# A change to a kernel

A Trainium2 kernel in raw Bass. Each change is traced through the code before it is run; then its result is given, and at the end why.

## The inputs

From the reference program:

~~~python
kernel_name = 'mk_xattn_seq_d2_seqx_r4_96f1b7'
~~~

The reference program's inputs, by name, type and shape:

~~~text
x: float32 [8, 256, 256]
ctx_1024: float32 [8, 256, 256]
L0_xattn_mmha_wq: float32 [256, 256]
L0_xattn_mmha_wq_b: float32 [256]
L0_xattn_mmha_wk: float32 [256, 256]
L0_xattn_mmha_wk_b: float32 [256]
L0_xattn_mmha_wv: float32 [256, 256]
L0_xattn_mmha_wv_b: float32 [256]
L0_xattn_mmha_wo: float32 [256, 256]
L0_xattn_mmha_wo_b: float32 [256]
L0_xattn_mha_wq: float32 [256, 256]
L0_xattn_mha_wq_b: float32 [256]
L0_xattn_mha_wk: float32 [256, 256]
L0_xattn_mha_wk_b: float32 [256]
L0_xattn_mha_wv: float32 [256, 256]
L0_xattn_mha_wv_b: float32 [256]
L0_xattn_mha_wo: float32 [256, 256]
L0_xattn_mha_wo_b: float32 [256]
L0_xattn_ln1_g: float32 [256]
L0_xattn_ln1_b: float32 [256]
L0_xattn_ln2_g: float32 [256]
L0_xattn_ln2_b: float32 [256]
L0_xattn_ln3_g: float32 [256]
L0_xattn_ln3_b: float32 [256]
L0_xattn_ffn_w1: float32 [256, 1024]
L0_xattn_ffn_b1: float32 [1024]
L0_xattn_ffn_w2: float32 [1024, 256]
L0_xattn_ffn_b2: float32 [256]
L1_xattn_sa_wq: float32 [256, 256]
L1_xattn_sa_bq: float32 [256]
L1_xattn_sa_wk: float32 [256, 256]
L1_xattn_sa_bk: float32 [256]
L1_xattn_sa_wv: float32 [256, 256]
L1_xattn_sa_bv: float32 [256]
L1_xattn_sa_wo: float32 [256, 256]
L1_xattn_sa_bo: float32 [256]
L1_xattn_ca_wq: float32 [256, 256]
L1_xattn_ca_bq: float32 [256]
L1_xattn_ca_wk: float32 [256, 256]
L1_xattn_ca_bk: float32 [256]
L1_xattn_ca_wv: float32 [256, 256]
L1_xattn_ca_bv: float32 [256]
L1_xattn_ca_wo: float32 [256, 256]
L1_xattn_ca_bo: float32 [256]
L1_xattn_ln1_g: float32 [256]
L1_xattn_ln1_b: float32 [256]
L1_xattn_ln2_g: float32 [256]
L1_xattn_ln2_b: float32 [256]
L1_xattn_ln3_g: float32 [256]
L1_xattn_ln3_b: float32 [256]
L1_xattn_router_w: float32 [256, 8]
L1_xattn_router_b: float32 [8]
L1_xattn_e_w1: float32 [8, 256, 1024]
L1_xattn_e_b1: float32 [8, 1024]
L1_xattn_e_w2: float32 [8, 1024, 256]
L1_xattn_e_b2: float32 [8, 256]
~~~

## The kernel

This version passes the check below. Parts that the changes do not touch are left out, as marked.

~~~python
from contextlib import ExitStack
import numpy as np
import concourse.bass as bass
from concourse import mybir
F32 = mybir.dt.float32
F32R = mybir.dt.float32r
BF16 = mybir.dt.bfloat16
U32 = mybir.dt.uint32
I32 = mybir.dt.int32
ALU = mybir.AluOpType
ACT = mybir.ActivationFunctionType
AX_X = mybir.AxisListType.X
P = 128
B, S, D = 8, 256, 256
H, DK = 16, 16
FF, E = 1024, 8
TILES = S // P
KC = D // P
FC = FF // P
HPC = H // KC
LANES = 4
TURNS = B // LANES
CALLS = 4
NCALL = CALLS * LANES
ALL_TILES = B * TILES
# ... lines 26 to 28 left out
GROUP = 256
GT = GROUP // P
TOP = 2
REGION = 2 * B * S
EXPERT_TILES = REGION // GROUP
SLOT_TILES = (TOP * B * S + E * (GROUP - 1)) // GROUP
assert SLOT_TILES % 2 == 1
# ... lines 36 to 41 stand in the diff
       "vector": {"max": 0.5, "q": 1.7, "k": 1.7, "wo": 1.2, "down": 2, "turn": 0.5, "out": 0.6, "ln": 1.3, "apply": 3, "router": 0.5},
       "gpsimd": {"T": 1, "ln": 1.4},
       "sync": {"ctx": 2, "q": 2, "k": 2, "shift": 1, "store": 1}}
MAX_PACE = 0.75
CAUSAL = (True, False, True, False)
def plan_slot(s):
    steps = []
    if 0 <= s - 3 < NCALL:
        c, lane = divmod(s - 3, LANES)
        steps += [(0.9, "weigh", lane, (c, 3)), (1.3, "out", lane, (c, 1)), (2.5, "turn", lane, c), (3.5, "out_T", lane, c), (5, "wo", lane, c)]
        if c == 1:
            steps += [(5.5, "ln", lane, FFN), (5.5, "apply", lane, FFN), (9.2, "T", lane, FFN)]
            steps += [(10.2 + j, "up", lane, j) for j in range(FC // 2)]
# ... lines 55 to 61 stand in the diff
            steps += [(1, "ctx", lane, 0)]
        if s == 0:
            steps += [(0, "ln", lane, c), (0, "apply", lane, c)]
        steps += [(1.5, "T", lane, c), (4, "q", lane, c), (6.5, "k", lane, c), (9, "v", lane, c)]
    if s + 1 < NCALL and (s + 1) // LANES != 2:
        c, lane = divmod(s + 1, LANES)
        steps += [(5.5, "ln", lane, c), (5.5, "apply", lane, c)]
    if 0 <= s - 1 < NCALL:
        c, lane = divmod(s - 1, LANES)
        steps += [(MAX_PACE * h, "max", lane, (c, h)) for h in range(H)]
        steps += [(MAX_PACE * H + 1.4, "shift", lane, c)]
    if 0 <= s - 2 < NCALL:
        c, lane = divmod(s - 2, LANES)
        steps += [(h + 0.1, "head", lane, (c, h)) for h in range(H)]
        steps += [(4 * g + 5.6, "weigh", lane, (c, g)) for g in range(3)]
        steps += [(10.7, "out", lane, (c, 0))]
# ... lines 78 to 81 left out
    for _, kind, lane, arg in STEPS:
# ... lines 83 to 86 left out
WORK_BANKS = 2
FREE_AT_FIRST = 1
USES = {"ctx": 1, "T": 1, "q": 1, "k": 1, "v": 1, "shift": 1, "turn": 2, "out_T": 1, "wo": 1, "up": 1, "down": 1, "final_T": 1, "router": 1, "rank": 1}
def count_work():
    uses, n = {}, 0
    for _, kind, lane, arg in STEPS:
# ... lines 93 to 96 left out
WORK, WORK_TOTAL, WORK_PER_BANK = count_work()
def build(nc, t, out):
    with ExitStack() as ctx:
        def sb(name, shape, dt=F32):
            return ctx.enter_context(nc.sbuf_tensor(name, shape, dt))
        x_rows = nc.dram_tensor("x_rows", [B, S, D], F32).ap()
        slots_x = nc.dram_tensor("slots_x", [X_TILES * GROUP, D], F32).ap()
        ident = sb("ident", [P, P])
        minus_half = sb("minus_half", [P, TILES])
        eps = sb("eps", [P, TILES])
# ... lines 107 to 115 stand in the diff
        def ring(n, name, shape, dt=F32):
            return [sb(f"{name}{i}", shape, dt) for i in range(n)]
        def psum(name):
            return ctx.enter_context(nc.psum_tensor(name, [P, 512], F32))
        def sem(name):
            return ctx.enter_context(nc.semaphore(name))
        wq = [sb(f"wq{c}", [P, KC, D]) for c in range(CALLS)]
        wk = [sb(f"wk{c}", [P, KC, D]) for c in range(CALLS)]
        wv = [sb(f"wv{c}", [P, KC, D]) for c in range(CALLS)]
        wo = [sb(f"wo{c}", [P, KC, D]) for c in range(CALLS)]
        w1 = sb("w1", [P, KC, FF])
        w2 = sb("w2", [P, FC, D])
# ... lines 128 to 136 left out
        post = {3: "L1_xattn_ln1", FINAL: "L1_xattn_ln2"}
        gain = {k: sb(f"gain_{k}", [P, D]) for k in post}
        shift = {k: sb(f"shift_{k}", [P, D]) for k in post}
# ... lines 140 to 142 left out
        x = ring(LANES, "x", [P, TILES, D])
        cT = ring(LANES, "cT", [P, KC, S])
        q_stack = ring(3, "q_stack", [P, HPC, S], F32R)
        k_stack = ring(3, "k_stack", [P, HPC, S], F32R)
        v = ring(3, "v", [P, TILES, H, 2 * DK])
        ctx_in = ring(2, "ctx_in", [P, TILES, D])
        h = ring(2, "h", [P, TILES, D])
# ... lines 150 to 156 stand in the diff
        before = sb("before", [P, P], BF16)
        ones = sb("ones", [P, P], BF16)
        logits = sb("logits", [P, TILES, E])
        ordered = sb("ordered", [P, TILES, E])
        index = sb("index", [P, TILES, E], U32)
        index_f = sb("index_f", [P, TILES, TOP])
        chosen = [sb(f"chosen{i}", [P, TILES, E]) for i in range(TOP)]
        both = sb("both", [P, TILES * E], BF16)
# ... lines 165 to 170 stand in the diff
        probs = ring(8, "probs", [P, TILES * S])
        inv_sum = sb("inv_sum", [P, TILES, H])
        o = sb("o", [P, TILES, D])
        oT = sb("oT", [P, KC, S])
        hidden = sb("hidden", [P, FC, S])
# ... lines 176 to 179 left out
        centred = sb("centred", [P, TILES, D])
        raw_q = [hidden[:, 2 * c:2 * c + 2, :] for c in range(CALLS)]
# ... lines 182 to 192 left out
        x_in = [sem(f"x_in{i}") for i in range(LANES)]
        ctx_loaded = [sem(f"ctx_loaded{i}") for i in range(2)]
        work_full = sem("work_full")
        work_free = [sem(f"work_free{i}") for i in range(WORK_BANKS)]
# ... lines 197 to 210 left out
        s1_free = [sem(f"s1_free{i}") for i in range(2)]
        s2_full = sem("s2_full")
        probs_ready = sem("probs_ready")
        weighed = [sem(f"weighed{i}") for i in range(2)]
        u_ready = [sem(f"u_ready{i}") for i in range(2)]
# ... lines 216 to 219 left out
        hidden_ready = sem("hidden_ready")
        final_T_ready = sem("final_T_ready")
        both_ready = sem("both_ready")
# ... lines 223 to 228 stand in the diff
            return it * TOTAL[kind] + PLACE[kind, lane, arg] + 1
        def filled(it, kind, lane, arg, j=0):
            return it * WORK_TOTAL + WORK[kind, lane, arg, j][0] + 1
        def bank(kind, lane, arg, j=0):
            return work[WORK[kind, lane, arg, j][1]]
        def freed(kind, lane, arg, j=0):
            return work_free[WORK[kind, lane, arg, j][1]]
        def bank_uses(it, kind, lane, arg, j=0):
            _, b, k = WORK[kind, lane, arg, j]
            return it * WORK_PER_BANK[b] + k + FREE_AT_FIRST
        def call(it, n):
            return it * NCALL + n
        def run(it, step, lag):
            own = [(at + lag.get(kind, 0), kind, lane, arg) for at, kind, lane, arg in STEPS if kind in step]
            for _, kind, lane, arg in sorted(own, key=lambda one: one[0]):
                step[kind](it, lane, arg)
        def exps_done(it, n, hd):
            return call(it, n) * H + hd + 1 + len(s2)
# ... lines 247 to 252 stand in the diff
        FIRST_ROWS = CALL_ROWS + 2
        REST_ROWS = (CALLS - 1) * CALL_ROWS + 2 + 2 * (len(pre) - 1) + 2 * len(post) + 2
        block = ctx.enter_context(nc.Block())
        @block.sync
        def _(sp):
            def rows_of(src, it, lane):
                return src.rearrange("b (t p) d -> p (b t) d", p=P)[:, bass.ds((it * LANES + lane) * TILES, TILES), :]
            def load_x(it, lane):
                sp.dma_start(x[lane][:], rows_of(t["x"], it, lane)).then_inc(x_in[lane], 16)
            def load_context(it, lane):
                sp.dma_start(ctx_in[lane % 2][:], rows_of(t["ctx_1024"], it, lane)).then_inc(ctx_loaded[lane % 2], 16)
            load_x(0, 0)
            load_context(0, 0)
            for c in range(CALLS):
                for w, key in ((raw_q, "q"), (raw_k, "k"), (wv, "v"), (wo, "o")):
                    sp.dma_start(w[c][:], t[layers[c].format(key)].rearrange("(k p) n -> p k n", p=P)).then_inc(loaded[c], 16)
# ... lines 269 to 276 stand in the diff
            sp.dma_start(slots_x[E * REGION:E * REGION + GROUP, :].rearrange("(g p) d -> p g d", p=P), zeros[:].unsqueeze(1).to_broadcast([P, GT, D])).then_inc(zeroed, 16)
            def stack_q(it, lane, c):
                buf = (c * LANES + lane) % 3
                sp.wait_ge(q_hi_ready, nth(it, "q", lane, c))
                for half in range(KC):
                    for row in (0, 2 * DK):
                        at = half * 64 + row
                        sp.dma_start(q_stack[buf][at:at + DK].bitcast(F32), q_hi[:, half, :].bitcast(F32)).then_inc(stacked[buf], 16)
                rows = q_stack[buf][3 * DK:3 * DK + 65:64].bitcast(F32)
                sp.dma_start(rows, zeros[0:2].unsqueeze(1).to_broadcast([2, HPC, S])).then_inc(stacked[buf], 16)
                sp.wait_ge(q_lo_ready, nth(it, "q", lane, c))
                for half in range(KC):
                    at = half * 64 + DK
                    sp.dma_start(q_stack[buf][at:at + DK].bitcast(F32), q_lo[:, half, :].bitcast(F32)).then_inc(stacked[buf], 16)
            def stack_k(it, lane, c):
                buf = (c * LANES + lane) % 3
                sp.wait_ge(k_hi_ready, nth(it, "k", lane, c))
                for half in range(KC):
                    for row in (0, DK):
                        at = half * 64 + row
                        sp.dma_start(k_stack[buf][at:at + DK].bitcast(F32), k_hi[:, half, :].bitcast(F32)).then_inc(stacked[buf], 16)
                sp.wait_ge(k_lo_ready, nth(it, "k", lane, c))
                for half in range(KC):
                    at = half * 64 + 2 * DK
                    sp.dma_start(k_stack[buf][at:at + DK].bitcast(F32), k_lo[:, half, :].bitcast(F32)).then_inc(stacked[buf], 16)
            def stack_shift(it, lane, c):
                sp.wait_ge(shift_T_ready, nth(it, "shift", lane, c))
                buf = (c * LANES + lane) % 3
                rows = q_stack[buf][3 * DK:3 * DK + 65:64].bitcast(F32)
                sp.dma_start(rows, neg_max_T[:].bitcast(F32)).then_inc(shift_stacked[buf], 16)
            def next_context(it, lane, _):
                sp.wait_ge(ctx_T_ready, nth(it, "ctx", lane, 0))
                if lane < 2:
                    load_context(it, lane + 2)
                else:
                    load_context((it + 1) % TURNS, lane - 2)
# ... lines 313 to 327 stand in the diff
        def _(pool):
            pool.memset(ident[:], 0.0)
            pool.memset(minus_half[:], -0.5)
            pool.memset(eps[:], EPS)
# ... lines 332 to 334 left out
            pool.memset(zeros[:], 0.0)
            pool.memset(ones[:], 1.0)
            pool.iota(iota_e[:], pattern=[[1, E]], base=0, channel_multiplier=0, allow_small_or_imprecise_dtypes=True)
            pool.iota(next_slot[:], pattern=[[REGION, E]], base=0, channel_multiplier=0, allow_small_or_imprecise_dtypes=True)
# ... lines 339 to 342 left out
            pool.drain()
# ... lines 344 to 348 left out
            pool.drain()
            pool.sem_inc(consts, 1)
            def inverse_root(it, lane, stage):
                pool.wait_ge(var_ready, nth(it, "ln", lane, stage))
                pool.tensor_tensor(var_eps[:], mean_var[:, :, 1], eps[:], ALU.add)
                pool.drain()
                pool.tensor_tensor(rstd[:], var_eps[:], minus_half[:], ALU.pow).then_inc(rstd_ready, 1)
            pool.wait_ge(loaded_rows, 16 * FIRST_ROWS)
            def add_bias(it, lane, stage):
                if stage == 1 and lane == 0:
                    pool.wait_ge(loaded_rest, 16 * REST_ROWS)
                pool.wait_ge(work_full, filled(it, "T", lane, stage))
# ... lines 361 to 378 stand in the diff
                return bank(kind, lane, arg, j)
            def transpose_rows(dst, src):
                for k in range(KC):
                    for i in range(TILES):
                        last = pe.transpose(dst[:, k * S + i * P:k * S + (i + 1) * P], src[:, i, k * P:(k + 1) * P], ident[:])
                return last
            def ctx_T(it, lane, _):
                pe.wait_ge(ctx_loaded[lane % 2], 16 * (it * 2 + lane // 2 + 1))
                transpose_rows(take(it, "ctx", lane, 0), ctx_in[lane % 2]).then_inc(work_full, 1)
            def rows_T(it, lane, stage):
# ... lines 389 to 391 left out
                else:
                    pe.wait_ge(h_ready, nth(it, "ln", lane, stage))
                    src = x[lane] if stage == 3 else h[lane % 2]
                transpose_rows(take(it, "T", lane, stage), src).then_inc(work_full, 1)
# ... lines 396 to 401 left out
            def project_q(it, lane, c):
                pe.wait_ge(reordered, c + 1)
                pe.wait_ge(hT_ready, nth(it, "T", lane, c))
                project(it, "q", lane, c, wq, hT[lane % 2])
            def project_k(it, lane, c):
                if not CAUSAL[c]:
                    pe.wait_ge(ctx_T_ready, nth(it, "ctx", lane, 0))
# ... lines 409 to 417 left out
            def scores_for_max(it, lane, arg):
# ... lines 419 to 422 left out
                pe.wait_ge(s1_free[hd % 2], call(it, n) * (H // 2) + hd // 2 + FREE_AT_FIRST)
# ... lines 424 to 432 left out
            def shift_T(it, lane, c):
                n = c * LANES + lane
                for i in range(2):
                    pe.wait_ge(s1_free[i], (call(it, n) + 1) * (H // 2) + FREE_AT_FIRST)
# ... lines 437 to 455 left out
            def weigh_values(it, lane, arg):
                c, g = arg
                n = c * LANES + lane
                dst, at = pv[g // 2], (g % 2) * S
                if g == 0:
                    pe.wait_ge(v_ready, nth(it, "v", lane, c))
                if g % 2 == 0:
                    pe.wait_ge(u_ready[g // 2], call(it, n) + FREE_AT_FIRST)
# ... lines 464 to 470 left out
                last.then_inc(weighed[g % 2], 1)
            def turn(it, lane, c):
                n = c * LANES + lane
                for i in range(2):
                    pe.wait_ge(u_ready[i], call(it, n) + 1 + FREE_AT_FIRST)
# ... lines 476 to 480 left out
            def out_T(it, lane, c):
                pe.wait_ge(o_ready, nth(it, "turn", lane, c))
                transpose_rows(take(it, "out_T", lane, c), o).then_inc(work_full, 1)
            def out_project(it, lane, c):
                pe.wait_ge(oT_ready, nth(it, "out_T", lane, c))
                project_rows(it, "wo", lane, c, wo[c], oT, KC)
            def final_T(it, lane, stage):
                pe.wait_ge(h_ready, nth(it, "ln", lane, stage))
                transpose_rows(take(it, "final_T", lane, stage), x[lane]).then_inc(work_full, 1)
            def router(it, lane, stage):
                pe.wait_ge(final_T_ready, nth(it, "final_T", lane, stage))
# ... lines 492 to 496 left out
            def rank(it, lane, stage):
                pe.wait_ge(both_ready, nth(it, "router", lane, stage))
# ... lines 499 to 501 left out
            def up(it, lane, j):
                if j == 0:
                    pe.wait_ge(loaded_ffn, 16 * 2)
                    pe.wait_ge(hT_ready, nth(it, "T", lane, FFN))
# ... lines 506 to 511 left out
            def down(it, lane, _):
                pe.wait_ge(hidden_ready, nth(it, "up", lane, FC // 2 - 1))
# ... lines 514 to 519 left out
        def _(act):
# ... lines 521 to 538 left out
            for k, name in post.items():
                act.dma_start(gain[k][:], t[name + "_g"].partition_broadcast(P)).then_inc(loaded_rest, 16)
                act.dma_start(shift[k][:], t[name + "_b"].partition_broadcast(P)).then_inc(loaded_rest, 16)
# ... lines 542 to 547 left out
            def ctx_T(it, lane, _):
                act.wait_ge(work_full, filled(it, "ctx", lane, 0))
                act.activation(cT[lane][:].rearrange("p k s -> p (k s)"), bank("ctx", lane, 0)[:], ACT.Copy).then_inc(freed("ctx", lane, 0), 1)
                act.drain()
                act.sem_inc(ctx_T_ready, 1)
            def rows_T(it, lane, stage):
                if stage == 1 and lane == 0:
                    act.wait_ge(loaded_rest, 16 * REST_ROWS)
                act.wait_ge(work_full, filled(it, "T", lane, stage))
                for k in range(KC):
                    dst, src = hT[lane % 2][:, k, :], bank("T", lane, stage)[:, k * S:(k + 1) * S]
                    if stage in pre:
                        last = act.activation(dst, src, ACT.Identity, bias=pre_shift[stage][:, k:k + 1], scale=pre_gain[stage][:, k:k + 1])
                    else:
                        last = act.activation(dst, src, ACT.Copy)
                last.then_inc(freed("T", lane, stage), 1)
                act.drain()
                act.sem_inc(hT_ready, 1)
            def final_T(it, lane, stage):
                act.wait_ge(work_full, filled(it, "final_T", lane, stage))
# ... lines 568 to 573 stand in the diff
                    for half in range(KC):
                        last = act.activation(dst[:, half, :], bank(kind, lane, c)[:, half * S:(half + 1) * S], ACT.Identity, bias=bias[:, c, half:half + 1])
                    last.then_inc(ready, 1)
                return step
            def shift_T(it, lane, c):
                act.wait_ge(work_full, filled(it, "shift", lane, c))
                act.activation(neg_max_T[:], bank("shift", lane, c)[0:H, 0:S], ACT.Copy).then_inc(shift_T_ready, 1)
                act.drain()
                act.sem_inc(freed("shift", lane, c), 1)
            def values(it, lane, c):
                act.wait_ge(work_full, filled(it, "v", lane, c))
                act.activation(v[(c * LANES + lane) % 3][:, :, :, 0:DK], bank("v", lane, c)[:].rearrange("p (t h d) -> p t h d", t=TILES, d=DK), ACT.Copy).then_inc(freed("v", lane, c), 1)
                act.drain()
                act.sem_inc(v_ready, 1)
            def out_T(it, lane, c):
                act.wait_ge(work_full, filled(it, "out_T", lane, c))
# ... lines 590 to 592 left out
                act.drain()
                act.sem_inc(freed("out_T", lane, c), 1)
            def up(it, lane, j):
                act.wait_ge(work_full, filled(it, "up", lane, j))
                for m in range(2):
                    f = 2 * j + m
                    act.activation(hidden[:, f, :], bank("up", lane, j)[:, m * S:(m + 1) * S], ACT.Relu, bias=b1[:, f:f + 1])
                act.drain()
                act.sem_inc(freed("up", lane, j), 1)
                act.sem_inc(hidden_ready, 1)
            def exps(it, lane, arg):
                c, hd = arg
                n = c * LANES + lane
                width = S + P if CAUSAL[c] else TILES * S
                act.wait_ge(s2_full, call(it, n) * H + hd + 1)
                if hd % 4 == 0:
                    act.wait_ge(weighed[hd // 4 % 2], call(it, n) * 2 + hd // 8 + FREE_AT_FIRST)
# ... lines 610 to 616 stand in the diff
                dve.memset(k_stack[i][:].bitcast(F32), 1.0)
                dve.memset(q_stack[i][:].bitcast(F32), 0.0)
            dve.drain()
# ... lines 620 to 627 left out
            dve.drain()
            dve.wait_ge(loaded_rows, 16 * FIRST_ROWS)
            dve.wait_ge(consts, 1)
            def norm(it, lane, stage):
                if stage == 0:
                    dve.wait_ge(x_in[lane], 16 * (it + 1))
# ... lines 634 to 636 left out
                dve.drain()
                for i in range(TILES):
                    dve.bn_aggr(mean_var[:, i, :], stats[:, i, :])
                dve.drain()
                dve.sem_inc(var_ready, 1)
            def apply_norm(it, lane, stage):
                src = x[lane]
                if stage in post:
                    for i in range(TILES):
                        dve.scalar_tensor_tensor(out=centred[:, i, :], in0=src[:, i, :], scalar=mean_var[:, i, 0:1], in1=gain[stage][:], op0=ALU.subtract, op1=ALU.mult)
                    dve.drain()
                dve.wait_ge(rstd_ready, nth(it, "ln", lane, stage))
# ... lines 649 to 654 left out
                dve.drain()
            def lo_part(kind, hi, dst, bias, hi_ready, ready):
                def step(it, lane, c):
# ... lines 658 to 663 left out
                    dve.drain()
                    dve.sem_inc(ready, 1)
                    dve.sem_inc(freed(kind, lane, c), 1)
                return step
            def row_max(it, lane, arg):
# ... lines 669 to 677 left out
                last.then_inc(s1_free[hd % 2], 1)
            def copy_out(it, lane, arg):
                c, i = arg
                n = c * LANES + lane
                dve.wait_ge(weighed[1], call(it, n) * 2 + i + 1 + FREE_AT_FIRST)
                dve.tensor_copy(u[n % 2][:, 2 * i:2 * i + 2, :].rearrange("p g s -> p (g s)"), pv[i][:]).then_inc(u_ready[i], 1)
            def normalise(it, lane, c):
                for qt in range(TILES):
# ... lines 686 to 688 left out
                    dve.drain()
                    dve.tensor_tensor(o[:, qt, :].rearrange("p (h d) -> p h d", d=DK), src[:, :, 0:DK],
                                      inv_sum[:, qt, :].unsqueeze(2).to_broadcast([P, H, DK]), ALU.mult).then_inc(freed("turn", lane, c, qt), 1)
                dve.drain()
                dve.sem_inc(o_ready, 1)
            def residual(it, kind, lane, arg, stage):
                dve.wait_ge(work_full, filled(it, kind, lane, arg))
                dve.wait_ge(x_biased, nth(it, "T", lane, stage))
                dve.tensor_tensor(x[lane][:], x[lane][:], bank(kind, lane, arg)[:].rearrange("p (t d) -> p t d", t=TILES), ALU.add).then_inc(x_ready, 1)
                dve.drain()
                dve.sem_inc(freed(kind, lane, arg), 1)
            def choose(it, lane, stage):
                dve.wait_ge(work_full, filled(it, "router", lane, stage))
                src = bank("router", lane, stage)[:, 0:TILES * E].rearrange("p (t e) -> p t e", e=E)
                dve.tensor_tensor(logits[:], src, router_b[:].unsqueeze(1).to_broadcast([P, TILES, E]), ALU.add).then_inc(freed("router", lane, stage), 1)
                dve.drain()
                for i in range(TILES):
                    dve.max(ordered[:, i, :], logits[:, i, :])
                dve.drain()
# ... lines 708 to 710 left out
                dve.drain()
                dve.tensor_copy(index_f[:], index[:, :, 0:TOP])
                dve.drain()
                wide = [P, TILES, E]
                for i in range(TOP):
                    dve.tensor_tensor(chosen[i][:], iota_e[:].unsqueeze(1).to_broadcast(wide), index_f[:, :, i:i + 1].to_broadcast(wide), ALU.is_equal)
                dve.drain()
                dve.tensor_tensor(both[:].rearrange("p (t e) -> p t e", e=E), chosen[0][:], chosen[1][:], ALU.add).then_inc(both_ready, 1)
            def give_slots(it, lane, stage):
                dve.wait_ge(work_full, filled(it, "rank", lane, stage))
                src = bank("rank", lane, stage)[:, 0:2 * TILES * E].rearrange("p (w t e) -> p w t e", w=2, e=E)
                for i in range(TILES):
                    dve.tensor_tensor(slot_e[:, i, :], src[:, 0, i, :], next_slot[:], ALU.add)
                    dve.drain()
                    dve.tensor_tensor(next_slot[:], src[:, 1, i, :], next_slot[:], ALU.add)
                    dve.drain()
                dve.sem_inc(freed("rank", lane, stage), 1)
                for i in range(TOP):
                    dve.tensor_tensor(slot_chosen[i][:], chosen[i][:], slot_e[:], ALU.mult)
                dve.drain()
                for i in range(TOP):
# ... lines 732 to 737 stand in the diff
                              "max": row_max, "out": copy_out, "turn": normalise,
                              "wo": lambda it, lane, c: residual(it, "wo", lane, c, c),
                              "down": lambda it, lane, _: residual(it, "down", lane, FFN, FFN),
                          "router": choose, "rank": give_slots}, LAG["vector"])
def count_residuals():
    place, n = {}, 0
    for _, kind, lane, arg in STEPS:
        if kind in ("wo", "down"):
            place[kind, lane, arg] = n
# ... lines 747 to 753 stand in the diff
        def two(name, shape, dt=F32):
            return [sb(f"{name}{i}", shape, dt) for i in range(2)]
        def sem(name):
            return ctx.enter_context(nc.semaphore(name))
        x_all = sb("x_all", [P, ALL_TILES, D])
        b1 = sb("e_b1", [P, E, FC])
        gain = sb("ln3_gain", [P, D])
        shift = sb("ln3_shift", [P, D])
# ... lines 762 to 769 stand in the diff
        past = sb("past", [P, PLACES, E])
        tiles_past = sb("tiles_past", [P, PLACES, E])
        passed = sb("passed", [P, PLACES])
        start = sb("start", [P, PLACES])
        source_f = sb("source_f", [P, PLACES])
        tile_expert = sb("tile_expert", [P, PLACES], I32)
        tile_source = sb("tile_source", [P, PLACES], I32)
        picks = TOP * ALL_TILES
# ... lines 778 to 780 left out
        share = sb("share", [P, ALL_TILES, TOP])
# ... lines 782 to 795 left out
        hidden = sb("e_hidden", [P, FC, GROUP])
        hidden_hi, hidden_lo = two("e_hidden_hi", [P, FC, GROUP], F32R), two("e_hidden_lo", [P, FC, GROUP], F32R)
        result = two("result", [P, GT, D])
        GOT = 4
        got = [sb(f"got{i}", [P, TOP, TILES, D]) for i in range(GOT)]
# ... lines 801 to 804 left out
        centred = sb("centred_e", [P, TILES, D])
        y = two("e_y", [P, TILES, D])
        bank = [ctx.enter_context(nc.psum_tensor(f"moe{i}", [P, 512], F32)) for i in range(8)]
        up_bank, down_bank, turn_bank = bank[0:4], bank[4:6], bank[6:8]
        slots_y = nc.dram_tensor("slots_y", [SLOT_TILES * GROUP, D], F32).ap()
        x_tiles = slots_x.rearrange("(s g p) d -> p (s g) d", p=P, g=GT)
        y_tiles = slots_y.rearrange("(s g p) d -> p (s g) d", p=P, g=GT)
        gate = sem("gate")
# ... lines 813 to 820 stand in the diff
        w1_loaded, w2_loaded = sem("w1_loaded"), sem("w2_loaded")
        b2_loaded = [sem(f"b2_loaded{i}") for i in range(2)]
        rows_loaded = [sem(f"rows_loaded{i}") for i in range(2)]
# ... lines 824 to 831 left out
        hidden_ready = sem("e_hidden_ready")
        hidden_hi_ready = sem("hidden_hi_ready")
# ... lines 834 to 838 left out
        gathered = [sem(f"gathered{b}") for b in range(B)]
# ... lines 840 to 844 left out
        QUARTERS = FC // 2
# ... lines 846 to 848 left out
        def _(sp):
# ... lines 850 to 855 left out
            def source(s):
                return sp.value_load(tile_source[0:1, bass.ds(s, 1)], min_val=0, max_val=E * EXPERT_TILES)
            def fetch_first(e):
                sp.dma_start(w1[:], w1_rows[:, bass.ds(e * KC, KC), :]).then_inc(w1_loaded, 16)
            def fetch_second(e):
                sp.dma_start(w2[:], w2_rows[:, bass.ds(e * FC, FC), :]).then_inc(w2_loaded, 16)
            def fetch_bias(e, i):
                sp.dma_start(b2_e[i][:].unsqueeze(1), t["L1_xattn_e_b2"][bass.ds(e, 1), :].partition_broadcast(P)).then_inc(b2_loaded[i], 16)
            def fetch_rows(at, i):
                sp.dma_start(rows[i][:], x_tiles[:, bass.ds(at * GT, GT), :]).then_inc(rows_loaded[i], 16)
            def write(s, i):
                sp.wait_ge(result_ready, s + 1)
                sp.dma_start(y_tiles[:, bass.ds(s * GT, GT), :], result[i][:]).then_inc(written[i], 16)
            sp.wait_ge(tiles_known, 1)
            e0, e1 = expert(0), expert(1)
            fetch_first(e0)
# ... lines 872 to 878 stand in the diff
            fetch_first(e1)
            sp.wait_ge(w2_lo_ready, QUARTERS)
            fetch_second(e1)
            fetch_bias(e1, 1)
            sp.dma_start(x_all[:], x_rows.rearrange("b (t p) d -> p (b t) d", p=P)).then_inc(x_loaded, 16)
            sp.dma_start(gain[:], t["L1_xattn_ln3_g"].partition_broadcast(P)).then_inc(small, 16)
            sp.dma_start(shift[:], t["L1_xattn_ln3_b"].partition_broadcast(P)).then_inc(small, 16)
            def step(n, i, e, at):
                sp.wait_ge(rows_T_full, n + 1)
                fetch_rows(at, i)
                sp.wait_ge(w1_lo_ready, (n + 2) * QUARTERS)
# ... lines 890 to 892 left out
            sp.wait_ge(w2_lo_ready, 2 * QUARTERS)
            fetch_second(e2)
            with sp.Fori(0, PAIRS) as j:
                for i in (1, 0):
                    n = j * 2 + 2 - i
                    e, next_e, at = expert(n + 2), expert(n + 1), source(n + 2)
# ... lines 899 to 901 left out
                    sp.wait_ge(w2_lo_ready, (n + 2) * QUARTERS)
# ... lines 903 to 911 left out
            for b in range(B):
                sp.wait_ge(y_ready, b + 1)
                sp.dma_start(out_rows[:, b * TILES:(b + 1) * TILES, :], y[b % 2][:]).then_inc(y_out[b % 2], 16)
            for i in range(2):
# ... lines 916 to 943 stand in the diff
                pool.wait_ge(written[i], 16 * (PAIRS + 1 - i) + WRITTEN_AT_FIRST)
            pool.wait_ge(results_known, 1)
            def inverse_root(b):
                pool.wait_ge(var_ready, b + 1)
                pool.tensor_tensor(rstd[:], var_eps[:], minus_half[:], ALU.pow).then_inc(rstd_ready, 1)
            for b in range(B):
                if b >= GOT:
                    pool.wait_ge(summed, b - GOT + 1)
                for m in range(TILES):
                    for j in range(TOP):
                        at = j * ALL_TILES + b * TILES + m
                        pool.indirect_dma_start(got[b % GOT][:, j, m, :], None, slots_y, bass.IndirectOffsetOnAxis(ap=result_slot[:, at:at + 1], axis=0)).then_inc(gathered[b], 16)
                if b >= 1:
                    inverse_root(b - 1)
            inverse_root(B - 1)
        @block.tensor
        def _(pe):
# ... lines 961 to 970 left out
            def up(n, i):
                pe.wait_ge(rows_lo_ready, n + 1)
                for q in range(QUARTERS):
                    pe.wait_ge(w1_lo_ready, n * QUARTERS + q + 1)
                    if not isinstance(n, int):
                        pe.wait_ge(hidden_ready, (n - 1) * QUARTERS + q + 1)
# ... lines 977 to 982 left out
            def down(n, i):
                for m in range(GT):
                    for f in range(FC):
                        if m == 0 and f % 2 == 0:
                            pe.wait_ge(w2_lo_ready, n * QUARTERS + f // 2 + 1)
                            pe.wait_ge(hidden_lo_ready, n * QUARTERS + f // 2 + 1)
# ... lines 989 to 1001 left out
        def _(act):
            def first_high(s, i, q):
# ... lines 1004 to 1006 left out
                act.activation(w1_hi[i][:, :, cols], w1[:, :, cols], ACT.Copy).then_inc(w1_hi_ready, 1)
            def step(n, i):
                act.wait_ge(rows_T_full, n + 1)
                act.activation(rows_hi[i][:].rearrange("p k g -> p (k g)"), turn_bank[i][:], ACT.Copy).then_inc(rows_hi_ready, 1)
                act.wait_ge(b1_ready, n + 1)
                for q in range(QUARTERS):
                    first_high(n + 1, 1 - i, q)
                    if not isinstance(n, int):
                        act.wait_ge(hidden_lo_ready, (n - 1) * QUARTERS + q + 1)
                    act.wait_ge(up_full, n * QUARTERS + q + 1)
                    for m in range(2):
# ... lines 1018 to 1028 stand in the diff
                first_high(0, 0, q)
            act.wait_ge(gaps, 2)
            act.activation(ratio[:], ratio[:], ACT.Exp).then_inc(exps, 1)
            step(0, 0)
            with act.Fori(0, PAIRS) as j:
                for i in (1, 0):
                    step(j * 2 + 2 - i, i)
        @block.vector
        def _(dve):
# ... lines 1038 to 1045 stand in the diff
            then(dve.tensor_scalar(tiles_i[:], counts[:], float(GROUP - 1), None, ALU.add))
            then(dve.tensor_scalar(tiles_i[:], tiles_i[:], GROUP.bit_length() - 1, None, ALU.logical_shift_right))
            dve.tensor_copy(tiles_f[:], tiles_i[:])
            then(dve.tensor_copy(ends[0][:], tiles_i[:]))
            at = 0
            for step in (1, 2, 4):
                dve.tensor_copy(ends[1 - at][:, 0:step], ends[at][:, 0:step])
                then(dve.tensor_tensor(ends[1 - at][:, step:], ends[at][:, step:], ends[at][:, :-step], ALU.add))
                at = 1 - at
            end = ends[at]
            then(dve.tensor_tensor(past[:], end[:].unsqueeze(1).to_broadcast([P, PLACES, E]), iota_s[:].unsqueeze(2).to_broadcast([P, PLACES, E]), ALU.is_le))
            dve.tensor_tensor(tiles_past[:], past[:], tiles_f[:].unsqueeze(1).to_broadcast([P, PLACES, E]), ALU.mult)
            then(dve.tensor_reduce(passed[:], past[:], AX_X, ALU.add))
            dve.tensor_reduce(start[:], tiles_past[:], AX_X, ALU.add)
            dve.tensor_scalar(tile_expert[:], passed[:], float(E - 1), None, ALU.min)
            then(dve.scalar_tensor_tensor(out=source_f[:], in0=passed[:], scalar=float(EXPERT_TILES), in1=iota_s[:], op0=ALU.mult, op1=ALU.add))
            then(dve.tensor_tensor(source_f[:], source_f[:], start[:], ALU.subtract))
            then(dve.tensor_scalar(tile_source[:], source_f[:], float(E * EXPERT_TILES), None, ALU.min))
            dve.sem_inc(tiles_known, 1)
            def fetch_bias(s, i):
                e = dve.value_load(tile_expert[0:1, bass.ds(s, 1)], min_val=0, max_val=E - 1)
                dve.tensor_copy(b1_e[i][:].unsqueeze(1), b1[:, bass.ds(e, 1), :]).then_inc(b1_ready, 1)
            def first_low(s, i, q):
                dve.wait_ge(w1_hi_ready, s * QUARTERS + q + 1)
                cols = slice(q * 2 * P, (q + 1) * 2 * P)
                dve.tensor_tensor(w1_lo[i][:, :, cols], w1[:, :, cols], w1_hi[i][:, :, cols].bitcast(F32), ALU.subtract).then_inc(w1_lo_ready, 1)
            def second_low(s, i, q):
                dve.wait_ge(w2_hi_ready, s * QUARTERS + q + 1)
# ... lines 1074 to 1077 left out
            def hidden_low(n, i, q):
                dve.wait_ge(hidden_hi_ready, n * QUARTERS + q + 1)
                dve.tensor_tensor(hidden_lo[i][:, 2 * q:2 * q + 2, :], hidden[:, 2 * q:2 * q + 2, :], hidden_hi[i][:, 2 * q:2 * q + 2, :].bitcast(F32), ALU.subtract).then_inc(hidden_lo_ready, 1)
            def add_bias(n, i, nth):
# ... lines 1082 to 1084 left out
                dve.tensor_tensor(result[i][:], down_bank[i][:].rearrange("p (g d) -> p g d", g=GT), b2_e[i][:].unsqueeze(1).to_broadcast([P, GT, D]), ALU.add).then_inc(result_ready, 1)
            def shares():
                dve.wait_ge(exps, 1)
# ... lines 1088 to 1091 left out
                dve.wait_ge(exps, 2)
# ... lines 1093 to 1095 left out
            def result_places():
# ... lines 1097 to 1106 left out
                dve.sem_inc(results_known, 1)
# ... lines 1108 to 1113 left out
            for i in range(2):
                dve.sem_inc(written[i], WRITTEN_AT_FIRST)
# ... lines 1116 to 1136 left out
            for b in range(B):
                rows_b = range(b * TILES, (b + 1) * TILES)
                dve.wait_ge(gathered[b], 16 * TOP * TILES)
# ... lines 1140 to 1176 left out
~~~

## The check

Each version is built for the chip and then run in the instruction-level simulator with its race detector on. The run must end, and the outputs must be finite and agree with the reference within bounds. A version can fail by a data race, a semaphore race, a deadlock, NaN or inf, wrong values, a read of memory that it has not written, or a refusal by the build. The simulator fills memory that was never written with NaN and refuses most reads of bytes that still belong to an earlier tile.

## Change 1, to the kernel above

~~~diff
--- before.py
+++ after.py
@@ -36,6 +36,7 @@
 PAIRS = SLOT_TILES // 2
 PLACES = SLOT_TILES + 2
 X_TILES = E * EXPERT_TILES + 1
+TAILS_AT_FIRST = 16 * E
 WRITTEN_AT_FIRST = 16
 FFN, FINAL = "ffn", "final"
 LAG = {"scalar": {"ctx": 1, "T": 0.5, "q": 1, "k": 1, "v": 1, "out_T": 0.5, "up": 0.7, "head": 0.3, "shift": 0.5, "final_T": 0.5},
@@ -55,7 +56,14 @@
             steps += [(14.4, "down", lane, FFN)]
         elif c == CALLS - 1:
             steps += [(5.5, "ln", lane, FINAL), (5.5, "apply", lane, FINAL), (12, "store", lane, FINAL), (12, "final_T", lane, FINAL),
-                      (14.4, "router", lane, FINAL), (19, "rank", lane, FINAL), (21, "scatter", lane, FINAL), (25, "reload", lane, FINAL)]
+                      (14.4, "router", lane, FINAL), (19, "rank", lane, FINAL), (21, "scatter", lane, FINAL)]
+            if lane == LANES - 1:
+                steps += [(24, "tails", lane, FINAL)]
+    if s in (0, 1):
+        steps += [(8, "load", s + 2, "late")]
+    if s == NCALL + 2:
+        steps += [(25, "free", lane, "late") for lane in (2, 3)]
+        steps += [(0, "load", lane, "early") for lane in (0, 1)]
     if s < NCALL:
         c, lane = divmod(s, LANES)
         if c == 0:
@@ -107,9 +115,11 @@
         top = sb("top", [P, ALL_TILES, E])
         slot_of = sb("slot_of", [P, TOP, ALL_TILES], U32)
         next_slot = sb("next_slot", [P, E])
-        attention_part(nc, t, x_rows, slots_x, ident, minus_half, eps, top, slot_of, next_slot)
-        moe_part(nc, t, out, x_rows, slots_x, ident, minus_half, top, slot_of, next_slot)
-def attention_part(nc, t, x_rows, slots_x, ident, minus_half, eps, top, slot_of, next_slot):
+        zeros = sb("zeros", [P, S])
+        tails_zeroed = ctx.enter_context(nc.semaphore("tails_zeroed"))
+        attention_part(nc, t, x_rows, slots_x, zeros, tails_zeroed, ident, minus_half, eps, top, slot_of, next_slot)
+        moe_part(nc, t, out, x_rows, slots_x, tails_zeroed, ident, minus_half, top, slot_of, next_slot)
+def attention_part(nc, t, x_rows, slots_x, zeros, tails_zeroed, ident, minus_half, eps, top, slot_of, next_slot):
     with ExitStack() as ctx:
         def sb(name, shape, dt=F32):
             return ctx.enter_context(nc.sbuf_tensor(name, shape, dt))
@@ -150,7 +160,6 @@
         hT = ring(2, "hT", [P, KC, S])
         u = ring(2, "u", [P, H // 4, S])
         q_hi, q_lo, k_hi, k_lo = (sb(n, [P, KC, S], F32R) for n in ("q_hi", "q_lo", "k_hi", "k_lo"))
-        zeros = sb("zeros", [P, S])
         router_w = sb("router_w", [P, KC, E])
         router_b = sb("router_b", [P, E])
         iota_e = sb("router_iota", [P, E])
@@ -165,6 +174,7 @@
         slot_e = sb("slot_e", [P, TILES, E])
         slot_chosen = [sb(f"slot_chosen{i}", [P, TILES, E]) for i in range(TOP)]
         slot_f = sb("slot_f", [P, TOP, TILES])
+        free_slot = sb("free_slot", [P, E], I32)
         slots = [sb(f"slots{i}", [P, TOP, TILES], U32) for i in range(LANES)]
         neg_max = sb("neg_max", [P, TILES, H])
         neg_max_T = sb("neg_max_T", [H, S], F32R)
@@ -223,6 +233,9 @@
         slots_ready = sem("slots_ready")
         scattered = [sem(f"scattered{i}") for i in range(LANES)]
         zeroed = sem("zeroed")
+        x_free = [sem(f"x_free{i}") for i in range(2)]
+        counted = sem("counted")
+        tails_gate = sem("tails_gate")
         gate = sem("scatter_gate")
         stored = sem("stored")
         def nth(it, kind, lane, arg):
@@ -247,6 +260,7 @@
         def buffer_uses(it, n):
             return it * len(range(n % 3, NCALL, 3)) + n // 3 + 1
         STACK_LOADS = 13
+        SCATTER = 16 * TOP * TILES
         layers = ["L0_xattn_mmha_w{}", "L0_xattn_mha_w{}", "L1_xattn_sa_w{}", "L1_xattn_ca_w{}"]
         biases = ["L0_xattn_mmha_w{}_b", "L0_xattn_mha_w{}_b", "L1_xattn_sa_b{}", "L1_xattn_ca_b{}"]
         CALL_ROWS = 2 * KC + 2
@@ -269,8 +283,6 @@
                 if c == 0:
                     load_x(0, 1)
                     load_context(0, 1)
-                    for lane in range(2, LANES):
-                        load_x(0, lane)
             for w, name in ((w1, "L0_xattn_ffn_w1"), (w2, "L0_xattn_ffn_w2")):
                 sp.dma_start(w[:], t[name].rearrange("(k p) n -> p k n", p=P)).then_inc(loaded_ffn, 16)
             sp.wait_ge(consts, 1)
@@ -313,15 +325,20 @@
             def store(it, lane, _):
                 sp.wait_ge(work_full, filled(it, "final_T", lane, FINAL))
                 sp.dma_start(rows_of(x_rows, it, lane), x[lane][:]).then_inc(stored, 16)
-            def reload(it, lane, _):
-                sp.wait_ge(scattered[lane], 16 * TOP * TILES * (it + 1))
-                load_x((it + 1) % TURNS, lane)
+            def load(it, lane, when):
+                if when == "late":
+                    sp.wait_ge(x_free[lane - 2], it + FREE_AT_FIRST)
+                    load_x(it, lane)
+                else:
+                    sp.wait_ge(scattered[lane], SCATTER * (it + 1))
+                    load_x((it + 1) % TURNS, lane)
             with sp.Fori(0, TURNS) as it:
-                run(it, {"ctx": next_context, "q": stack_q, "k": stack_k, "shift": stack_shift, "store": store, "reload": reload}, LAG["sync"])
+                run(it, {"ctx": next_context, "q": stack_q, "k": stack_k, "shift": stack_shift, "store": store, "load": load}, LAG["sync"])
             sp.wait_ge(zeroed, 16)
-            sp.wait_ge(stored, 16 * B)
+            for lane in (0, 1):
+                sp.wait_ge(x_in[lane], 16 * (TURNS + 1))
             for lane in range(LANES):
-                sp.wait_ge(x_in[lane], 16 * (TURNS + 1))
+                sp.wait_ge(scattered[lane], SCATTER * TURNS)
             for i in range(2):
                 sp.wait_ge(ctx_loaded[i], 16 * (2 * TURNS + 1))
         @block.gpsimd
@@ -361,18 +378,24 @@
                 row = b2[:] if stage == FFN else bo[:, stage, :]
                 pool.tensor_tensor(x[lane][:], x[lane][:], row.unsqueeze(1).to_broadcast([P, TILES, D]), ALU.add).then_inc(x_biased, 1)
             def scatter(it, lane, stage):
+                if lane == 0:
+                    pool.wait_ge(tails_zeroed, 16 * E * it + TAILS_AT_FIRST)
                 pool.wait_ge(slots_ready, nth(it, "rank", lane, stage))
                 pool.sem_inc(gate, 1)
                 for i in range(TILES):
                     for j in range(TOP):
                         pool.indirect_dma_start(slots_x, bass.IndirectOffsetOnAxis(ap=slots[lane][:, j, i:i + 1], axis=0), x[lane][:, i, :], None).then_inc(scattered[lane], 16)
+            def free_x(it, lane, _):
+                pool.wait_ge(scattered[lane], SCATTER * (it + 1))
+                pool.sem_inc(x_free[lane - 2], 1)
             with pool.Fori(0, TURNS) as it:
-                run(it, {"ln": inverse_root, "T": add_bias, "scatter": scatter}, LAG["gpsimd"])
+                run(it, {"ln": inverse_root, "T": add_bias, "scatter": scatter, "free": free_x}, LAG["gpsimd"])
         @block.tensor
         def _(pe):
-            for free in (*work_free, *s1_free, *u_ready, *weighed):
+            for free in (*x_free, *work_free, *s1_free, *u_ready, *weighed):
                 pe.sem_inc(free, FREE_AT_FIRST)
             pe.sem_inc(probs_ready, len(s2))
+            pe.sem_inc(tails_zeroed, TAILS_AT_FIRST)
             pe.wait_ge(consts, 1)
             def take(it, kind, lane, arg, j=0):
                 pe.wait_ge(freed(kind, lane, arg, j), bank_uses(it, kind, lane, arg, j))
@@ -568,6 +591,14 @@
                 act.activation(hT[lane % 2][:].rearrange("p k s -> p (k s)"), bank("final_T", lane, stage)[:], ACT.Copy).then_inc(final_T_ready, 1)
                 act.drain()
                 act.sem_inc(freed("final_T", lane, stage), 1)
+            def tails(it, lane, _):
+                for i in range(LANES):
+                    act.wait_ge(scattered[i], SCATTER * (it + 1))
+                act.wait_ge(counted, it + 1)
+                act.sem_inc(tails_gate, 1)
+                for e in range(E):
+                    at = act.value_load(free_slot[0:1, e:e + 1], min_val=0, max_val=E * REGION - GROUP)
+                    act.dma_start(slots_x[bass.ds(at, GROUP), :].rearrange("(g p) d -> p g d", p=P), zeros[:].unsqueeze(1).to_broadcast([P, GT, D])).then_inc(tails_zeroed, 16)
             def hi_part(kind, dst, bias, ready):
                 def step(it, lane, c):
                     act.wait_ge(work_full, filled(it, kind, lane, c))
@@ -610,7 +641,7 @@
                 act.activation(probs[hd % 8][:, 0:width], s2[hd % 2][:, 0:width], ACT.Exp, scale=SCALE).then_inc(probs_ready, 1)
             with act.Fori(0, TURNS) as it:
                 run(it, {"ctx": ctx_T, "v": values, "T": rows_T, "q": hi_part("q", q_hi, bq, q_hi_ready), "k": hi_part("k", k_hi, bk, k_hi_ready),
-                              "shift": shift_T, "head": exps, "out_T": out_T, "up": up, "final_T": final_T}, LAG["scalar"])
+                              "shift": shift_T, "head": exps, "out_T": out_T, "up": up, "final_T": final_T, "tails": tails}, LAG["scalar"])
         @block.vector
         def _(dve):
             for i in range(2):
@@ -732,6 +763,8 @@
                     dve.tensor_reduce(slot_f[:, i, :], slot_chosen[i][:], AX_X, ALU.add)
                 dve.drain()
                 dve.tensor_copy(slots[lane][:], slot_f[:]).then_inc(slots_ready, 1)
+                if lane == LANES - 1:
+                    dve.tensor_copy(free_slot[:], next_slot[:]).then_inc(counted, 1)
                 dve.tensor_copy(slot_of[:, :, bass.ds((it * LANES + lane) * TILES, TILES)], slot_f[:])
             with dve.Fori(0, TURNS) as it:
                 run(it, {"ln": norm, "apply": apply_norm, "q": lo_part("q", q_hi, q_lo, bq, q_hi_ready, q_lo_ready), "k": lo_part("k", k_hi, k_lo, bk, k_hi_ready, k_lo_ready),
@@ -747,7 +780,7 @@
             n += 1
     return place
 X_PLACE = count_residuals()
-def moe_part(nc, t, out, x_rows, slots_x, ident, minus_half, top, slot_of, next_slot):
+def moe_part(nc, t, out, x_rows, slots_x, tails_zeroed, ident, minus_half, top, slot_of, next_slot):
     with ExitStack() as ctx:
         def sb(name, shape, dt=F32):
             return ctx.enter_context(nc.sbuf_tensor(name, shape, dt))
@@ -762,8 +795,6 @@
         iota_e = sb("iota_e", [P, E])
         iota_s = sb("iota_s", [P, PLACES])
         counts = sb("counts", [P, E])
-        free_slot = sb("free_slot", [P, E], I32)
-        zeros = sb("e_zeros", [P, D])
         tiles_i = sb("tiles_i", [P, E], I32)
         tiles_f = sb("tiles_f", [P, E])
         ends = [sb(f"ends{i}", [P, E]) for i in range(2)]
@@ -813,8 +844,6 @@
         small = sem("small_loaded")
         x_loaded = sem("x_loaded")
         made = sem("made")
-        counted = sem("counted")
-        tails_zeroed = sem("tails_zeroed")
         gaps, exps = sem("gaps"), sem("exps")
         tiles_known = sem("tiles_known")
         results_known = sem("results_known")
@@ -872,7 +901,7 @@
             fetch_second(e0)
             fetch_bias(e0, 0)
             at0, at1 = source(0), source(1)
-            sp.wait_ge(tails_zeroed, 16 * E)
+            sp.wait_ge(tails_zeroed, 16 * E * TURNS + TAILS_AT_FIRST)
             fetch_rows(at0, 0)
             fetch_rows(at1, 1)
             sp.wait_ge(w1_lo_ready, QUARTERS)
@@ -916,28 +945,20 @@
                 sp.wait_ge(y_out[i], 16 * (B // 2))
         @block.gpsimd
         def _(pool):
-            pool.memset(zeros[:], 0.0)
             pool.iota(iota_e[:], pattern=[[1, E]], base=0, channel_multiplier=0, allow_small_or_imprecise_dtypes=True)
             pool.iota(iota_s[:], pattern=[[1, PLACES]], base=0, channel_multiplier=0, allow_small_or_imprecise_dtypes=True)
             pool.drain()
             pool.sem_inc(made, 1)
-            def hidden_high(n, i):
-                for q in range(QUARTERS):
-                    pool.wait_ge(hidden_ready, n * QUARTERS + q + 1)
-                    pool.sem_inc(gate, 1)
-                    pool.tensor_copy(hidden_hi[i][:, 2 * q:2 * q + 2, :], hidden[:, 2 * q:2 * q + 2, :]).then_inc(hidden_hi_ready, 1)
             def second_high(s, i):
                 pool.wait_ge(w2_loaded, 16 * (s + 1))
                 pool.sem_inc(gate, 1)
                 for q in range(QUARTERS):
                     pool.tensor_copy(w2_hi[i][:, 2 * q:2 * q + 2, :], w2[:, 2 * q:2 * q + 2, :]).then_inc(w2_hi_ready, 1)
             second_high(0, 0)
-            hidden_high(0, 0)
             second_high(1, 1)
             with pool.Fori(0, PAIRS) as j:
                 for i in (1, 0):
                     n = j * 2 + 2 - i
-                    hidden_high(n, i)
                     pool.wait_ge(down_full, n)
                     second_high(n + 1, 1 - i)
             for i in range(2):
@@ -1018,11 +1039,8 @@
                         f = 2 * q + m
                         last = act.activation(hidden[:, f, :], up_bank[q][:, m * GROUP:(m + 1) * GROUP], ACT.Gelu, bias=b1_e[i][:, f:f + 1])
                     last.then_inc(hidden_ready, 1)
-            act.wait_ge(made, 1)
-            act.wait_ge(counted, 1)
-            for e in range(E):
-                at = act.value_load(free_slot[0:1, e:e + 1], min_val=0, max_val=E * REGION - GROUP)
-                act.dma_start(slots_x[bass.ds(at, GROUP), :].rearrange("(g p) d -> p g d", p=P), zeros[:].unsqueeze(1).to_broadcast([P, GT, D])).then_inc(tails_zeroed, 16)
+                    act.drain()
+                    act.activation(hidden_hi[i][:, 2 * q:2 * q + 2, :], hidden[:, 2 * q:2 * q + 2, :], ACT.Copy).then_inc(hidden_hi_ready, 1)
             act.wait_ge(gaps, 1)
             act.activation(gap[:].rearrange("p t e -> p (t e)"), gap[:].rearrange("p t e -> p (t e)"), ACT.Exp).then_inc(exps, 1)
             for q in range(QUARTERS):
@@ -1038,8 +1056,6 @@
             def then(_):
                 dve.drain()
             wide = [P, ALL_TILES, E]
-            then(dve.tensor_copy(free_slot[:], next_slot[:]))
-            dve.sem_inc(counted, 1)
             dve.tensor_tensor(gap[:], top[:], top[:, :, 0:1].to_broadcast(wide), ALU.subtract).then_inc(gaps, 1)
             dve.wait_ge(made, 1)
             then(dve.scalar_tensor_tensor(out=counts[:], in0=iota_e[:], scalar=-float(REGION), in1=next_slot[:], op0=ALU.mult, op1=ALU.add))
~~~

### Trace

1. Hunks in order.
   - `TAILS_AT_FIRST = 16 * E` = 128 is added.
   - Plan: `reload` is gone. New steps are `tails` (slot 18, time 24), `load ... "late"` (slots 0 and 1, lanes 2 and 3), and `free` and `load ... "early"` (slot 18).
   - `zeros` and `tails_zeroed` move to `build`. `free_slot` moves to the attention part. `x_free` (two), `counted`, `tails_gate` and `SCATTER` = 16·2·2 = 64 appear.
   - Sync: the first loads of lanes 2 and 3 are dropped, `load` replaces `reload`, and the closing waits change.
   - Pool: `scatter` waits on `tails_zeroed`, and `free_x` is new. PE seeds `x_free` and `tails_zeroed`.
   - ACT: `tails` is new. DVE copies `next_slot` into `free_slot`.
   - MoE: the wait before `fetch_rows` becomes 16·8·2 + 128 = 384. `hidden_high` leaves Pool and becomes an ACT copy. The old tail code, `e_zeros` and DVE's copy go.

2. x loads by count, TURNS = 2. Lanes 0 and 1 get one load before the loop and one early load per turn, so `x_in` ends at 48, matching `16 * (TURNS + 1)`. Lanes 2 and 3 get one late load per turn. DVE's stage 0 wait is `16 * (it + 1)`: 16, then 32. Lane 2 loads in slot 0 and its first norm is in slot 1 at 5.5; lane 3 loads in slot 1 and its norm is in slot 2. Counts and order agree.

3. Can a late load overwrite x while its scatter reads it? In turn 0 the wait is `x_free >= 1`, met by PE's seed. In turn 1 it is 2, which needs `free_x` of turn 0, after `scattered[lane] >= 64`. Pool's increment itself depends on the turn 0 load, so it cannot stand in for the seed. Closed by `pool.wait_ge(scattered[lane], SCATTER * (it + 1))`.

4. Can sync block itself? The early loads sit at time 0 of slot 18 and wait for scatters of lanes 0 and 1. After them comes the lane 3 `store`. Ranks of lanes 0 and 1 do not need that store, and the last q, k and shift steps belong to earlier slots. In turn 1 the late load waits for Pool's `free`, which needs lane 3's scatter, not a sync instruction of turn 1. No cycle.

5. `tails` in turn 0: ACT waits for four `scattered` values of 64 and `counted >= 1`, then issues eight DMAs, so `tails_zeroed` goes 128 → 256. Pool's first scatter of turn 1 waits for 128·1 + 128 = 256. Lanes 1 to 3 follow it on Pool. After turn 1 the value is 384, as MoE expects. Next-turn scatter increments cannot satisfy ACT's old wait, since scatter itself waits for the tails.

6. Do the tails overlap each other or real rows? REGION is 4096 and one expert receives at most 2048 distinct rows. The zero span is 256 rows, inside the region. Turn 1 scatters replace zeros of turn 0 only after the wait in step 5, and the final tails start at the final count. The maximum address is inside `slots_x`.

7. `free_slot`: DVE writes it after the drains on `next_slot` and increments `counted` on that copy. In turn 1 its rewrite follows rank of lane 3, which follows ACT's `final_T` of turn 1, behind the turn 0 value loads in ACT's stream. `zeros` is [128, 256], D is 256, and Pool's memset precedes `consts`. It outlives both parts, so the tail source bytes stay valid.

8. `hidden_hi` on ACT: `act.drain()` stands between Gelu and the copy reading `hidden`, so the same-engine read is covered. Output is F32R through `ACT.Copy`, as for `w1_hi`. There are four increments per step, as before. Who protects `hidden_hi[i]` from down(n−2)? ACT has waited for `up_full` of n; the order of up and down on PE is in omitted lines, so this rests on PE issuing down(n−2) before up(n). DVE's reads two steps back are covered by `hidden_lo_ready` of n−1. Pool's remaining `second_high` keeps `down_full` and `w2_loaded`.

9. Removed MoE waits: `made` on ACT guarded only `e_zeros`. DVE still waits for `made` before `iota_e`, and reads `next_slot` from its own earlier, drained writes. Nothing missing there.

10. Closing waits of sync. The removed line is `sp.wait_ge(stored, 16 * B)`. `store` writes `x_rows` and increments `stored`; MoE later issues `sp.dma_start(x_all[:], x_rows...)`. Does any other printed line wait for `stored`? None does, and the semaphore is not passed to `moe_part`. The new waits name `x_in[0]`, `x_in[1]`, `scattered`, `zeroed` and `ctx_loaded`.

11. Could those imply the stores? Scatter and store only read the same x; scatter completion says nothing about the store. The last store, lane 3 of turn 1, is issued at slot 18 time 13, after the early loads at time 0, so even those loads' completion does not follow it. The last 256 rows of `x_rows` are written by that store, no printed line waits for its own semaphore `stored`, and `x_all` reads them. The Trainium skill's DMA page says a DMA reading what an earlier one writes must wait on its semaphore; the same queue does not order them.

12. Correction to the weight of step 11: the in-loop pair, store reading `x[lane]` and load rewriting it, also has no wait for `stored` in printed lines. That pair may be accepted because earlier descriptors finish reading first, or because the detector orders a queue wholly. The latter would hide the `x_rows` pair too. The read guarantee does not extend to a write followed by a read. The same store also reads `x[3]`, whose SBUF bytes the MoE part takes over.

13. Weighing: the turn counters, tails, late loads and ACT copy hold up, with PE's order in step 8 unseen. The pair without a wait for `stored` is `store` into `x_rows` against the load of `x_all`. Forecast: a data race on `x_rows`, with real doubt about whether same-queue order is credited.

Verdict before the run: it fails with a data race (chance of passing: 44 in 100).

### Result

The version passed the check.

## Why change 1 passed

A near version failed with a data race:

~~~text
RaceCondition: Single-core race (core 0)
WRITE(slots_x) without proper synchronization with prior op WRITE(slots_x) that updates tails_zeroed to 128, but this WRITE only waited on tails_zeroed >= 0. Both are SDMA packets (numbered per (queue, engine) ring, over the whole run, in the order their producers registered them): prior is packets on HWDGE queue of Activation (qActDynamicHW) engines 0,1,2,3,4,5,6,7,8,9,10,11,12,13,14,15 (#45 on engine 0); current is packet #16 on SWDGE queue 0 (qPoolDynamic) engine 0: different DMA queues, and nothing but a waited semaphore orders packets across queues. Remedy: wait the earlier DMA's semaphor [cut]
[cut]
~~~

From that version to this one (the hunks that bear on the fault; 6 others are left out):

~~~diff
--- before.py
+++ after.py
@@ -37,4 +37,5 @@
 PLACES = SLOT_TILES + 2
 X_TILES = E * EXPERT_TILES + 1
+TAILS_AT_FIRST = 16 * E
 WRITTEN_AT_FIRST = 16
 FFN, FINAL = "ffn", "final"
@@ -58,5 +59,5 @@
                       (14.4, "router", lane, FINAL), (19, "rank", lane, FINAL), (21, "scatter", lane, FINAL)]
             if lane == LANES - 1:
-                steps += [(19.8, "tails", lane, FINAL)]
+                steps += [(24, "tails", lane, FINAL)]
     if s in (0, 1):
         steps += [(8, "load", s + 2, "late")]
@@ -379,4 +379,6 @@
                 pool.tensor_tensor(x[lane][:], x[lane][:], row.unsqueeze(1).to_broadcast([P, TILES, D]), ALU.add).then_inc(x_biased, 1)
             def scatter(it, lane, stage):
+                if lane == 0:
+                    pool.wait_ge(tails_zeroed, 16 * E * it + TAILS_AT_FIRST)
                 pool.wait_ge(slots_ready, nth(it, "rank", lane, stage))
                 pool.sem_inc(gate, 1)
@@ -394,4 +396,5 @@
                 pe.sem_inc(free, FREE_AT_FIRST)
             pe.sem_inc(probs_ready, len(s2))
+            pe.sem_inc(tails_zeroed, TAILS_AT_FIRST)
             pe.wait_ge(consts, 1)
             def take(it, kind, lane, arg, j=0):
@@ -590,4 +593,6 @@
                 act.sem_inc(freed("final_T", lane, stage), 1)
             def tails(it, lane, _):
+                for i in range(LANES):
+                    act.wait_ge(scattered[i], SCATTER * (it + 1))
                 act.wait_ge(counted, it + 1)
                 act.sem_inc(tails_gate, 1)
~~~

The riskiest place is `slots_x`, written by `act.dma_start` in `tails` and by Pool's `indirect_dma_start` in `scatter`. The zero tails start at `next_slot`, where the next turn's rows go.

`pool.wait_ge(tails_zeroed, 16 * E * it + TAILS_AT_FIRST)` orders them. In turn 0 it asks for 128, PE's seed. In turn 1 it asks for 256, the seed plus eight tails of 16. Turn 1's tails cannot help meet it, because ACT first waits for `scattered` at 128 in every lane, and those scatters follow the same Pool wait. Within a turn, `act.wait_ge(scattered[i], SCATTER * (it + 1))` puts the tails after the rows.

The near version has neither wait. Its message names a tail DMA that brings `tails_zeroed` to 128, the eighth of turn 0, and a scatter that waited for 0. If one scatter makes one packet per engine, counted from 0, packet #16 is likely turn 1's first, after 16 in turn 0. The message states the deciding rule: across queues only a waited semaphore orders packets.

The last `store` to `x_rows` and the `x_all` load share sync's queue. That alone does not explain the pass: within one ring a later packet's write comes after an earlier packet's read, but a read after an earlier write is not ordered. After that store sync issues `fetch_first(e0)` on the same queue, and before the `x_all` load it waits for `w1_lo_ready`, whose first counts need `w1_loaded` at 16. The DMA page denies that the queue alone orders the pair, but it also says that each engine's completion increment lands only after every earlier write from that engine, so by then the store has landed; not run on a chip.

The trace in hindsight. Step 13 turned the missing `stored` wait into a race for the checker. Steps 10 and 11 read the code correctly: `sp.wait_ge(stored, 16 * B)` is gone, and lane 3's last store comes after the early loads. Step 12 raised the possibility that the detector orders a queue wholly; it does not order a read after an earlier write. The printed code shows that `store` and the `x_all` load are both `sp.dma_start`, so they share a queue, which alone gives this pair no order. The old kernel was protected by the removed wait; the passing version is protected by the later fetches on that queue and sync's waits for `w1_lo_ready` and `w2_lo_ready`.

Step 12 also says that the last store reads `x[3]`, whose bytes the MoE part takes over. Which tensor lands there is not printed, and the pass names no such conflict.

Steps 5 and 6 close the real risk, `slots_x`, with the right counts: 128, 256, 384. Step 8 depends on PE lines that are left out.

To carry over. When zero fills and scatters to one DRAM tensor move into a loop on different queues, check a wait in both directions and recount it with the seed. When a completion wait is dropped between two DMAs of one queue, look for another wait: within one ring a write after an earlier read is ordered, but a read or a write after an earlier write is not, and nothing is ordered across engines.
